# A change to a kernel

A Trainium2 kernel in raw Bass. Each change is traced through the code before it is run; then its result is given, and at the end why.

## The inputs

From the reference program:

~~~python
kernel_name = 'mk_cond_resid_d2_seqx_r4_3ade89'
~~~

The reference program's inputs, by name, type and shape:

~~~text
x: float32 [128, 64, 1024]
cond_128: float32 [128, 128]
fside_S_0: float32 [64]
L0_cond_weight: float32 [64, 16, 9]
L0_cond_c_weight: float32 [64, 128]
L1_cond_W0: float32 [128, 128]
L1_cond_b0: float32 [128]
L1_cond_W1: float32 [128, 128]
L1_cond_b1: float32 [128]
L1_cond_W2: float32 [128, 8]
L1_cond_b2: float32 [8]
L1_cond_weight: float32 [8, 64, 64, 1]
L1_cond_bias_k: float32 [8, 64]
~~~

## The kernel

This version passes the check below.

~~~python
from contextlib import ExitStack
import numpy as np
import concourse.bass as bass
from concourse import mybir
F32 = mybir.dt.float32
ALU = mybir.AluOpType
ACT = mybir.ActivationFunctionType
AX = mybir.AxisListType
P = 128
NS, C, L = 128, 64, 1024
G, TAPS, PAD = 4, 9, 4
CG = C // G
KQ = 2
CC = CG // KQ
PH = 4
NT = 3
S = 8
NU = NS // S
PR = S // 2
NP = NS // 2
H = L // 2
Q = H // 2
NJ = Q // PH
KE = 8
D = 128
XW = H + 2 * PAD
BANK = 512
RT = 4
RO = 4
CH = C // (RT * RO)
CK = 80
MLP_PARTS = {"condt": NS, "w0": D, "w1": D, "w2": KE, "b0": 1, "b1": 1, "fside": 1,
             "cw": C, "parity": 2, "pairs": NP, "turn": RO, "same": CG, "eye": P,
             "ones": P, "b2": KE}
MLP_COLS = sum(MLP_PARTS.values())
def build(nc, x, conv_w, mlp, const_w, mix_w, out):
    ctx = ExitStack()
    with ctx:
        def sb(name, shape, dt=F32):
            return ctx.enter_context(nc.sbuf_tensor(name, shape, dt))
        def ps(name, shape):
            return ctx.enter_context(nc.psum_tensor(name, shape, F32))
        def sem(name):
            return ctx.enter_context(nc.semaphore(name))
        xin = [sb(f"xin{i}", [P, CC, XW]) for i in range(2)]
        xph = [[sb(f"xph{i}{c}", [P, G, S // 2, NJ + 2, 2]) for c in range(2)] for i in range(2)]
        ycol = sb("ycol", [P, 2, S // 2, NJ // 16, PH, G, 8])
        ynat = [sb(f"ynat{i}", [P, S // 2, PH, 2, NJ, 2]) for i in range(2)]
        zout = sb("zout", [P, PR, L])
        mixt = sb("mixt", [P, C, NS])
        mixv = [sb(f"mixv{i}", [P, S, C]) for i in range(2)]
        wraw = sb("wraw", [P, NT * G + 1, C])
        wsum = wraw[:, 0:NT * G].rearrange("p (b g) c -> p b g c", b=NT)
        mlps = sb("mlps", [P, MLP_COLS])
        cut = dict(zip(MLP_PARTS, np.cumsum([0, *MLP_PARTS.values()])))
        condt, w0s, w1s, w2s, b0s, b1s, fsides, cws, parity, pairs, turn, same, eye, ones, b2s = (
            mlps[:, cut[n]:cut[n] + MLP_PARTS[n]] for n in MLP_PARTS)
        warm = sb("warm", [P, 1])
        negmax, esum, erec = sb("negmax", [P, 1]), sb("esum", [P, 1]), sb("erec", [P, 1])
        expv = sb("expv", [P, KE])
        att = sb("att", [P, RT * RO, KE])
        beta = sb("beta", [CK, NS])
        gsum = sb("gsum", [P, C])
        gsides = sb("gsides", [P, 2, C])
        gam = sb("gam", [P, NP])
        gamu = [sb(f"gamu{i}", [P, PR]) for i in range(2)]
        gprod = zout[:, 0, 0:KE * C].rearrange("p (e c) -> p e c", e=KE)
        attt = zout[:, 0, KE * C:].rearrange("p (o b) -> p o b", o=RO)
        mixw = zout[:, 1, 0:CH * P].rearrange("p (a c) -> p a c", a=CH)
        consts = zout[0:CK, 1, CH * P:]
        h1, h2 = zout[:, 2, 0:NS], zout[:, 2, NS:2 * NS]
        yps = ps("yps", [P, G * BANK])
        zps = ps("zps", [P, 4 * BANK])
        gps = zps[:, 2 * BANK:3 * BANK]
        sps = zps[:, 3 * BANK:4 * BANK]
        x_in = [sem(f"x_in{i}") for i in range(2)]
        x_first = sem("x_first")
        z_out = [sem(f"z_out{o}") for o in range(PR)]
        mlp_in, const_in, w_in, mix_in = (sem(n) for n in ("mlp_in", "const_in", "w_in", "mix_in"))
        zeroed = sem("zeroed")
        margins = sem("margins")
        turned = sem("turned")
        conv_begun, conv_done = sem("conv_begun"), sem("conv_done")
        ycol_made = sem("ycol_made")
        ynat_made = sem("ynat_made")
        mixv_made = sem("mixv_made")
        gam_mm = sem("gam_mm")
        gam_made = sem("gam_made")
        mix_begun, mix_done = sem("mix_begun"), sem("mix_done")
        z_made = sem("z_made")
        z_act, z_dve = sem("z_act"), sem("z_dve")
        last_mixes = sem("last_mixes")
        z_first = sem("z_first")
        w_sum = sem("w_sum")
        mm = sem("mm")
        act_mlp = sem("act_mlp")
        soft = sem("soft")
        beta_mm = sem("beta_mm")
        beta_made = sem("beta_made")
        const_eye = sem("const_eye")
        mix_eye = sem("mix_eye")
        const_mm = sem("const_mm")
        const_sum = sem("const_sum")
        gam_cut = sem("gam_cut")
        agg_mm = sem("agg_mm")
        agg_out = sem("agg_out")
        def x_block(u, k, t, at, n):
            return x.rearrange("(u t s) (g k c) l -> u t k (s g) c l", t=2, s=S // 2, k=KQ, c=CC)[
                bass.ds(u, 1), t, k][:, :, :, at:at + n].rearrange("u q c l -> (u q) c l")
        def x_places(slot, i, k, t, at, n):
            first = C * i + 32 * k + t
            return xin[slot][first:C * i + 32 * k + 32:2][:, :, at - H * i + PAD:at - H * i + PAD + n]
        x_from, x_to = (0, H - PAD), (H + PAD, L)
        x_cut = [i * H + Q + PAD for i in range(2)]
        def z_rows(u, o):
            return out.rearrange("(b s) c l -> b (s c) l", s=2)[bass.ds(PR * u + o, 1)].rearrange("b p l -> (b p) l")
        def z_last(i, o):
            banks = (yps, zps)[i][:, 2 * BANK * (o // 2):2 * BANK * (o // 2) + 2 * BANK]
            return banks.rearrange("p (c i q j) -> p i c q j", c=2, i=2, q=PH)[:, o % 2]
        def out_last(i, o):
            return zout[:, o, H * i:H * i + H]
        block = ctx.enter_context(nc.Block())
        @block.sync
        def _(sp):
            def load(u, slot):
                if not (isinstance(u, int) and u < 2):
                    sp.wait_ge(turned, 2 * u - 2)
                for k in range(KQ):
                    for t in range(2):
                        sp.dma_start(x_places(slot, 0, k, t, 0, H + PAD),
                                     x_block(u, k, t, 0, H + PAD)).then_inc(x_in[slot], 16)
            def store(u, o):
                sp.wait_ge(z_made, 8 * u + 2 * o + 2)
                sp.dma_start(z_rows(u, o), zout[:, o]).then_inc(z_out[o], 16)
            sp.dma_start(wraw[:], conv_w).then_inc(w_in, 16)
            for k in range(KQ):
                for t in range(2):
                    sp.dma_start(x_places(0, 0, k, t, 0, x_cut[0]), x_block(0, k, t, 0, x_cut[0])).then_inc(x_first, 16)
            sp.dma_start(mlps[:], mlp).then_inc(mlp_in, 16)
            for k in range(KQ):
                for t in range(2):
                    sp.dma_start(x_places(0, 0, k, t, x_cut[0], x_to[0] - x_cut[0]),
                                 x_block(0, k, t, x_cut[0], x_to[0] - x_cut[0])).then_inc(x_in[0], 16)
            sp.dma_start(consts, const_w).then_inc(const_in, 16)
            sp.dma_start(mixw, mix_w).then_inc(mix_in, 16)
            load(1, 1)
            load(2, 0)
            load(3, 1)
            for u in range(2):
                store(u, 0)
                store(u, 1)
                load(u + 4, u % 2)
                store(u, 2)
                store(u, 3)
            with sp.Fori(3, NU // 2) as i:
                for c in range(2):
                    store(2 * i + c - 4, 0)
                    store(2 * i + c - 4, 1)
                    load(2 * i + c, c)
                    store(2 * i + c - 4, 2)
                    store(2 * i + c - 4, 3)
            for u in range(NU - 4, NU - 1):
                for o in range(PR):
                    store(u, o)
            for o in range(PR):
                sp.wait_ge(z_first, o + 1)
                sp.dma_start(z_rows(NU - 1, o)[:, 0:H], out_last(0, o)).then_inc(z_out[o], 16)
            for o in (0, 2, 1, 3):
                sp.wait_ge((z_act, z_dve)[o // 2], o % 2 + 1)
                sp.dma_start(z_rows(NU - 1, o)[:, H:L], out_last(1, o)).then_inc(z_out[o], 16)
            for o in range(PR):
                sp.wait_ge(z_out[o], 16 * NU + 16)
        @block.gpsimd
        def _(pool):
            def matrices(u, slot):
                if not (isinstance(u, int) and u < 2):
                    pool.wait_ge(z_made, 8 * u - 8)
                nc.gpsimd.tensor_copy(mixv[slot][:], mixt[:, :, bass.ds(S * u, S)].rearrange("p c b -> p b c")
                                      ).then_inc(mixv_made, 1)
                nc.gpsimd.tensor_copy(gamu[slot][:], gam[:, bass.ds(PR * u, PR)]).then_inc(gam_cut, 1)
            nc.gpsimd.memset(warm[:], 0.0).then_inc(zeroed, 1)
            pool.wait_ge(mlp_in, 16)
            pool.wait_ge(const_in, 16)
            experts = consts[0:C].rearrange("p (e c) -> p e c", e=KE)
            nc.gpsimd.tensor_tensor(experts, experts, eye[0:C, 0:C].unsqueeze(1).broadcast_to([C, KE, C]),
                                    ALU.add).then_inc(const_eye, 1)
            pool.wait_ge(mix_in, 16)
            for a in range(CH):
                own = mixw[:, a].rearrange("p (d h g c) -> p d h g c", d=2, h=2, g=G)[:, :, :, a]
                nc.gpsimd.tensor_tensor(own, own, same.rearrange("p (h c) -> p h c", h=2).unsqueeze(1)
                                        .broadcast_to([P, 2, 2, 8]), ALU.add).then_inc(mix_eye, 1)
            pool.wait_ge(agg_out, 2 * CH)
            pool.wait_ge(gam_made, 1)
            matrices(0, 0)
            matrices(1, 1)
            with pool.Fori(1, NU // 2) as i:
                for c in range(2):
                    matrices(2 * i + c, c)
        @block.scalar
        def _(act):
            def load(u, slot):
                if not (isinstance(u, int) and u < 2):
                    act.wait_ge(turned, 2 * u - 2)
                for k in range(KQ):
                    for t in range(2):
                        act.dma_start(x_places(slot, 1, k, t, H - PAD, H + PAD),
                                      x_block(u, k, t, H - PAD, H + PAD)).then_inc(x_in[slot], 16)
            def evacuate(u, slot, o):
                if o == 0:
                    act.wait_ge(gam_cut, u + 1)
                act.wait_ge(mix_done, 4 * u + o + 1)
                if not (isinstance(u, int) and u < 1):
                    act.wait_ge(z_out[o], 16 * u)
                for c in range(2):
                    at = 2 * BANK * (o % 2) + BANK * c
                    nc.scalar.activation(
                        zout[:, o].rearrange("p (i c j q) -> p c i j q", i=2, c=2, q=PH)[:, c],
                        zps[:, at:at + BANK].rearrange("p (q i j) -> p i j q", q=PH, i=2),
                        ACT.Identity, bias=gamu[slot][:, o:o + 1]).then_inc(z_made, 1)
            def evacuate_last(i, o, made):
                if i == 0 and o == 0:
                    act.wait_ge(gam_cut, NU)
                if i == 0:
                    act.wait_ge(z_out[o], 16 * (NU - 1))
                act.wait_ge(last_mixes, 4 * i + 2 * (o // 2) + 2)
                nc.scalar.activation(out_last(i, o).rearrange("p (c j q) -> p c j q", c=2, q=PH),
                                     z_last(i, o).rearrange("p c q j -> p c j q"),
                                     ACT.Identity, bias=gamu[1][:, o:o + 1]).then_inc(made, 1)
            def gather(a, i):
                act.wait_ge(agg_mm, 4 * a + 2 * i + 2)
                at = RT * RO * a + 2 * RO * i
                nc.scalar.activation(mixt[:, at:at + 2 * RO].rearrange("p c b -> p (c b)"),
                                     zps[:, 2 * BANK * i:2 * BANK * i + 2 * BANK], ACT.Copy).then_inc(agg_out, 1)
            for k in range(KQ):
                for t in range(2):
                    act.dma_start(x_places(0, 1, k, t, x_from[1], x_cut[1] - x_from[1]),
                                  x_block(0, k, t, x_from[1], x_cut[1] - x_from[1])).then_inc(x_first, 16)
            act.wait_ge(zeroed, 1)
            nc.scalar.activation(warm[:], warm[:], ACT.Gelu)
            for k in range(KQ):
                for t in range(2):
                    act.dma_start(x_places(0, 1, k, t, x_cut[1], L - x_cut[1]),
                                  x_block(0, k, t, x_cut[1], L - x_cut[1])).then_inc(x_in[0], 16)
            act.wait_ge(mlp_in, 16)
            act.wait_ge(mm, 1)
            nc.scalar.activation(h1, sps[:, 0:NS], ACT.Gelu, bias=b0s).then_inc(act_mlp, 1)
            act.wait_ge(beta_mm, 1)
            nc.scalar.activation(beta[0:C], gps[0:C, 0:NS], ACT.Identity, bias=fsides[0:C]).then_inc(beta_made, 1)
            act.wait_ge(mm, 2)
            nc.scalar.activation(h2, sps[:, NS:2 * NS], ACT.Gelu, bias=b1s).then_inc(act_mlp, 1)
            load(1, 1)
            act.wait_ge(soft, 1)
            nc.scalar.activation(expv[:], sps[:, 2 * NS:2 * NS + KE], ACT.Exp, bias=negmax[:],
                                 accum_out=esum[:]).then_inc(act_mlp, 1)
            load(2, 0)
            act.wait_ge(gam_mm, 1)
            nc.scalar.activation(gam[:], gps[:, 0:NP], ACT.Copy).then_inc(gam_made, 1)
            for a in range(CH):
                gather(a, 0)
                gather(a, 1)
            load(3, 1)
            for u in range(2):
                for o in range(PR):
                    evacuate(u, u, o)
                    if o == 1:
                        load(u + 4, u)
            with act.Fori(3, NU // 2) as i:
                for c in range(2):
                    for o in range(PR):
                        evacuate(2 * i + c - 4, c, o)
                        if o == 1:
                            load(2 * i + c, c)
            for u in range(NU - 4, NU - 1):
                for o in range(PR):
                    evacuate(u, u % 2, o)
            for o in range(PR):
                evacuate_last(0, o, z_first)
            for o in range(2):
                evacuate_last(1, o, z_act)
        @block.vector
        def _(dve):
            def phases(u, slot, c):
                if isinstance(u, int) and u == 0:
                    if c == 0:
                        dve.wait_ge(margins, 4)
                        dve.wait_ge(x_first, 128)
                    else:
                        dve.wait_ge(x_in[0], 128)
                else:
                    if c == 0:
                        dve.wait_ge(x_in[slot], 64 * u + 128 - 64 * slot)
                    if not (isinstance(u, int) and u < 2):
                        dve.wait_ge(conv_done, 4 * u - 4)
                nc.vector.transpose(
                    xph[slot][c][:].rearrange("q g s j t -> q j s g t"),
                    xin[slot][:, :, Q * c:Q * c + Q + 2 * PH].rearrange("q c (j p) -> q j c p", p=PH)).then_inc(turned, 1)
            def y_columns(u, g):
                dve.wait_ge(conv_done, 4 * u + g + 1)
                if g == 0 and not (isinstance(u, int) and u < 1):
                    dve.wait_ge(ynat_made, 2 * u)
                nc.vector.transpose(
                    ycol[:, :, :, :, :, g].rearrange("p i s j q c -> p i (s j) q c"),
                    yps[:, 2 * BANK * (g % 2):2 * BANK * (g % 2) + 2 * BANK]).then_inc(ycol_made, 1)
            def y_natural(u, slot, i):
                if i == 0:
                    dve.wait_ge(ycol_made, 4 * u + 4)
                    if not (isinstance(u, int) and u < 2):
                        dve.wait_ge(mix_done, 4 * u - 4)
                nc.vector.transpose(
                    ynat[slot][:, :, :, i].rearrange("p s q (j i) t -> p s j q (i t)", i=16),
                    ycol[:, i].rearrange("p s j q g c -> p (s j q g c)")).then_inc(ynat_made, 1)
            for i in range(2):
                nc.vector.memset(xin[i][0:C, :, 0:PAD], 0.0).then_inc(margins, 1)
                nc.vector.memset(xin[i][C:P, :, H + PAD:], 0.0).then_inc(margins, 1)
            nc.vector.memset(beta[C:CK], 1.0).then_inc(beta_made, 1)
            dve.wait_ge(w_in, 16)
            nc.vector.tensor_tensor(wsum[:, 1], wsum[:, 1], wraw[:, NT * G:].broadcast_to([P, G, C]),
                                    ALU.add).then_inc(w_sum, 1)
            phases(0, 0, 0)
            phases(0, 0, 1)
            dve.wait_ge(mm, 3)
            nc.vector.tensor_reduce(negmax[:], sps[:, 2 * NS:2 * NS + KE], AX.X, ALU.max, negate=True).then_inc(soft, 1)
            y_columns(0, 0)
            dve.wait_ge(act_mlp, 3)
            nc.vector.reciprocal(erec[:], esum[:]).then_inc(soft, 1)
            dve.wait_ge(soft, 2)
            nc.vector.tensor_scalar(att[:], expv[:].unsqueeze(1).broadcast_to([P, RT * RO, KE]),
                                    erec[:], None, ALU.mult).then_inc(soft, 1)
            dve.wait_ge(const_mm, 1)
            nc.vector.tensor_tensor(gprod, gps.rearrange("p (e c) -> p e c", e=KE),
                                    expv[:].unsqueeze(2).broadcast_to([P, KE, C]), ALU.mult).then_inc(const_sum, 1)
            y_columns(0, 1)
            dve.wait_ge(const_sum, 1)
            nc.vector.tensor_reduce(gsum[:], gprod.rearrange("p e c -> p c e"), AX.X, ALU.add).then_inc(const_sum, 1)
            dve.wait_ge(mm, 4)
            nc.vector.tensor_tensor(attt, sps[:, 0:NS].unsqueeze(1).broadcast_to([P, RO, NS]),
                                    turn.unsqueeze(2).broadcast_to([P, RO, NS]), ALU.mult).then_inc(soft, 1)
            dve.wait_ge(const_sum, 2)
            for k in range(2):
                nc.vector.tensor_scalar(gsides[:, k], gsum[:], erec[:], parity[:, k:k + 1],
                                        ALU.mult, ALU.mult).then_inc(const_sum, 1)
            phases(1, 1, 0)
            y_columns(0, 2)
            phases(1, 1, 1)
            y_columns(0, 3)
            y_natural(0, 0, 0)
            y_natural(0, 0, 1)
            def step(u, slot, more=True):
                for g in range(G):
                    y_columns(u, g)
                    if more and g < 2:
                        phases(u + 1, 1 - slot, g)
                for i in range(2):
                    y_natural(u, slot, i)
            for u in range(1, 3):
                step(u, u % 2)
            with dve.Fori(2, NU // 2) as i:
                for c in range(2):
                    step(2 * i - 1 + c, 1 - c)
            step(NU - 1, 1, more=False)
            dve.wait_ge(gam_cut, NU)
            for o in range(2, PR):
                dve.wait_ge(z_first, PR)
                dve.wait_ge(last_mixes, 8)
                nc.vector.tensor_scalar(out_last(1, o).rearrange("p (c j q) -> p c j q", c=2, q=PH),
                                        z_last(1, o).rearrange("p c q j -> p c j q"),
                                        gamu[1][:, o:o + 1], None, ALU.add).then_inc(z_dve, 1)
        @block.tensor
        def _(pe):
            def aggregate(a):
                for r in range(RT):
                    if a > 0 and r % 2 == 0:
                        pe.wait_ge(agg_out, 2 * a - 1 + r // 2)
                    nc.tensor.matmul(zps[:, BANK * r:BANK * r + BANK], mixw[32 * r:32 * r + 32, a],
                                     attt[32 * r:32 * r + 32].rearrange("p o b -> p (o b)"),
                                     start=True, stop=True).then_inc(agg_mm, 1)
            def conv(u, slot, g, quarters=range(2)):
                if g == 0 or len(quarters) < 2:
                    pe.wait_ge(turned, 2 * u + 1 + quarters[-1])
                if not (isinstance(u, int) and u < 1 and g < 2):
                    pe.wait_ge(ycol_made, 4 * u + g - 1)
                pe.sem_inc(conv_begun, 1)
                for b in range(NT):
                    for i in range(2):
                        rows = slice(C * i, C * i + C)
                        for c in quarters:
                            at = 2 * BANK * (g % 2) + BANK * i
                            last = nc.tensor.matmul(
                                yps[C * c:C * c + C, at:at + BANK].rearrange("p (s f) -> p s f", s=S // 2),
                                wsum[rows, b, g],
                                xph[slot][c][rows, g, :, b:b + NJ].rearrange("p s j t -> p s (j t)"),
                                start=b == 0, stop=b == NT - 1)
                if quarters[-1] == 1:
                    last.then_inc(conv_done, 1)
            def mix(u, slot, o):
                if o == 0:
                    pe.wait_ge(ynat_made, 2 * u + 2)
                    pe.wait_ge(mixv_made, u + 1)
                if not (isinstance(u, int) and u < 1 and o < 2):
                    pe.wait_ge(z_made, 8 * u + 2 * o - 2)
                pe.sem_inc(mix_begun, 1)
                for c in range(2):
                    rows = slice(C * c, C * c + C)
                    at = 2 * BANK * (o % 2) + BANK * c
                    for s in range(2):
                        last = nc.tensor.matmul(
                            zps[C * s:C * s + C, at:at + BANK], mixv[slot][rows, 2 * o + s],
                            ynat[slot][rows, 2 * (o % 2) + s, :, :, :, o // 2].rearrange("p q i j -> p (q i j)"),
                            start=True, stop=True)
                last.then_inc(mix_done, 1)
            def mix_last(i, o):
                for c in range(2):
                    rows = slice(C * c, C * c + C)
                    for s in range(2):
                        last = nc.tensor.matmul(
                            z_last(i, o)[C * s:C * s + C, c], mixv[1][rows, 2 * o + s],
                            ynat[1][rows, 2 * (o % 2) + s, :, i, :, o // 2], start=True, stop=True)
                last.then_inc(last_mixes, 1)
            def step(u, slot):
                conv(u, slot, 0)
                conv(u, slot, 1)
                mix(u - 1, 1 - slot, 0)
                mix(u - 1, 1 - slot, 1)
                conv(u, slot, 2)
                conv(u, slot, 3)
                mix(u - 1, 1 - slot, 2)
                mix(u - 1, 1 - slot, 3)
            pe.wait_ge(mlp_in, 16)
            nc.tensor.matmul(sps[:, 0:NS], w0s, condt, start=True, stop=True).then_inc(mm, 1)
            nc.tensor.matmul(gps[0:C, 0:NS], cws, condt, start=True, stop=True).then_inc(beta_mm, 1)
            pe.wait_ge(w_sum, 1)
            conv(0, 0, 0, range(1))
            pe.wait_ge(act_mlp, 1)
            nc.tensor.matmul(sps[:, NS:2 * NS], w1s, h1, start=True, stop=True).then_inc(mm, 1)
            conv(0, 0, 1, range(1))
            pe.wait_ge(act_mlp, 2)
            nc.tensor.matmul(sps[:, 2 * NS:2 * NS + KE], h2, w2s, start=True, stop=False)
            nc.tensor.matmul(sps[:, 2 * NS:2 * NS + KE], ones[0:1], b2s[0:1], start=False, stop=True).then_inc(mm, 1)
            conv(0, 0, 0, range(1, 2))
            conv(0, 0, 1, range(1, 2))
            pe.wait_ge(beta_made, 2)
            pe.wait_ge(const_eye, 1)
            nc.tensor.matmul(gps, beta[:], consts, start=True, stop=True).then_inc(const_mm, 1)
            conv(0, 0, 2)
            pe.wait_ge(soft, 3)
            nc.tensor.matmul(sps[:, 0:NS], att[:].rearrange("p o e -> p (o e)"), eye,
                             start=True, stop=True).then_inc(mm, 1)
            conv(0, 0, 3)
            pe.wait_ge(const_sum, 4)
            nc.tensor.matmul(gps[:, 0:NP], gsides[:].rearrange("p s c -> p (s c)"), pairs,
                             start=True, stop=True).then_inc(gam_mm, 1)
            pe.wait_ge(soft, 4)
            pe.wait_ge(mix_eye, CH)
            pe.wait_ge(gam_made, 1)
            for a in range(CH):
                aggregate(a)
                conv(1, 1, a)
            mix(0, 0, 0)
            mix(0, 0, 1)
            conv(2, 0, 0)
            mix(0, 0, 2)
            mix(0, 0, 3)
            conv(2, 0, 1)
            mix(1, 1, 0)
            mix(1, 1, 1)
            conv(2, 0, 2)
            conv(2, 0, 3)
            mix(1, 1, 2)
            mix(1, 1, 3)
            with pe.Fori(2, NU // 2) as i:
                for c in range(2):
                    step(2 * i - 1 + c, 1 - c)
            u = NU - 1
            conv(u, 1, 0)
            conv(u, 1, 1)
            mix(u - 1, 0, 0)
            mix(u - 1, 0, 1)
            conv(u, 1, 2)
            mix(u - 1, 0, 2)
            mix(u - 1, 0, 3)
            conv(u, 1, 3)
            pe.wait_ge(mixv_made, NU)
            pe.wait_ge(ycol_made, 4 * NU)
            for i in range(2):
                pe.wait_ge(ynat_made, 2 * NU - 1 + i)
                for o in range(PR):
                    if i == 1 and o % 2 == 0:
                        pe.wait_ge(z_made, 8 * u - 2 + o)
                    mix_last(i, o)
_p = np.arange(P)
K_CH = _p // 8 % 4 * CG + _p // 32 % 2 * 8 + _p % 8
def constants():
    c_in, phase_in = _p // PH % CG, _p % PH
    m = np.arange(C)
    c_out, phase_out = m // 32 * 8 + m % 8, m // 8 % PH
    residual = (c_in[:, None] == c_out) & (phase_in[:, None] == phase_out)
    parity = np.arange(NS)[:, None] % 2 == np.arange(2)
    pairs = np.arange(NS)[:, None] // 2 == np.arange(NP)
    turn = _p[:, None] // KE % RO == np.arange(RO)
    same = _p[:, None] // KE == np.arange(CG)
    return residual.astype(np.float32)[:, None], parity, pairs, turn, same
def conv_places(w):
    w = w.reshape(G, 2, 8, CG, TAPS).transpose(3, 0, 1, 2, 4)
    at = np.zeros((2, CG, PH, NT, G, 2, PH, 8), w.dtype)
    for b in range(NT):
        for p in range(PH):
            for q in range(PH):
                if 0 <= PH * b + p - q < TAPS:
                    at[:, :, p, b, :, :, q, :] = w[..., PH * b + p - q]
    return at.reshape(P, NT * G, C)
def kernel(**inputs):
    import concourse.bacc as bacc
    from concourse.bass_utils import run_bass_kernel_spmd
    a = {n: np.asarray(v) for n, v in inputs.items()}
    residual, parity, pairs, turn, same = constants()
    mix_w = a["L1_cond_weight"].reshape(KE, CH, RT, RO, C).transpose(2, 3, 0, 1, 4).reshape(P, CH, C)[:, :, K_CH]
    const_w = np.zeros((CK, KE * C), np.float32)
    const_w[:C] = a["L1_cond_weight"].reshape(KE * C, C).T
    const_w[C] = a["L1_cond_bias_k"].reshape(-1)
    mlp = np.zeros((P, MLP_COLS), np.float32)
    at = 0
    for name, v in {
            "condt": a["cond_128"].T, "w0": a["L1_cond_W0"], "w1": a["L1_cond_W1"], "w2": a["L1_cond_W2"],
            "b0": a["L1_cond_b0"][:, None], "b1": a["L1_cond_b1"][:, None], "fside": a["fside_S_0"][:, None],
            "cw": a["L0_cond_c_weight"].T, "parity": parity, "pairs": pairs, "turn": turn, "same": same,
            "eye": np.eye(P), "ones": np.ones((1, P)), "b2": a["L1_cond_b2"][None]}.items():
        mlp[:len(v), at:at + MLP_PARTS[name]] = v
        at += MLP_PARTS[name]
    arrays = {
        "x": a["x"], "conv_w": np.concatenate([conv_places(a["L0_cond_weight"]), residual], 1), "mlp": mlp,
        "const_w": const_w, "mix_w": mix_w,
    }
    arrays = {f"in_{n}": np.ascontiguousarray(v) for n, v in arrays.items()}
    nc = bacc.Bacc("TRN2", target_bir_lowering=False, num_devices=1)
    args = [nc.dram_tensor(n, v.shape, mybir.dt.from_np(v.dtype), kind="ExternalInput").ap() for n, v in arrays.items()]
    args.append(nc.dram_tensor("out", (NS, C, L), F32, kind="ExternalOutput").ap())
    build(nc, *args)
    r = run_bass_kernel_spmd(nc, [arrays], core_ids=[0])
    return r.results[0]["out"]
~~~

## The check

Each version is built for the chip and then run in the instruction-level simulator with its race detector on. The run must end, and the outputs must be finite and agree with the reference within bounds. A version can fail by a data race, a semaphore race, a deadlock, NaN or inf, wrong values, a read of memory that it has not written, or a refusal by the build. The simulator fills memory that was never written with NaN and refuses most reads of bytes that still belong to an earlier tile. The race detector takes semaphore waits and drains, with what follows from them, as order. Queue order serves between TensorE's matmuls and transposes, except in the row-tile case below; on another engine it does not order a compute instruction's write after an earlier compute instruction's read, whatever the distance. It also counts as data races, when nothing orders them, two engines on one PSUM bank and 32-partition quadrant, reads included; two matmuls from different row tiles of one tiling mode into one bank and quadrant; and two Pool instructions in which different Q7 cores both read or both write the same 16 partitions, the cores being counted from each operand's start partition. A wait on an engine's compute instruction covers its earlier compute instructions. Most reads of SBUF or PSUM bytes last written under another tensor's name are refused, padding included.

## Change 1, to the kernel above

~~~diff
--- before.py
+++ after.py
@@ -100,6 +100,7 @@
         const_eye = sem("const_eye")
         mix_eye = sem("mix_eye")
         const_mm = sem("const_mm")
+        const_out = sem("const_out")
         const_sum = sem("const_sum")
         gam_cut = sem("gam_cut")
         agg_mm = sem("agg_mm")
@@ -132,11 +133,10 @@
             def store(u, o):
                 sp.wait_ge(z_made, 8 * u + 2 * o + 2)
                 sp.dma_start(z_rows(u, o), zout[:, o]).then_inc(z_out[o], 16)
-            sp.dma_start(wraw[:], conv_w).then_inc(w_in, 16)
             for k in range(KQ):
                 for t in range(2):
                     sp.dma_start(x_places(0, 0, k, t, 0, x_cut[0]), x_block(0, k, t, 0, x_cut[0])).then_inc(x_first, 16)
-            sp.dma_start(mlps[:], mlp).then_inc(mlp_in, 16)
+            sp.dma_start(wraw[:], conv_w).then_inc(w_in, 16)
             for k in range(KQ):
                 for t in range(2):
                     sp.dma_start(x_places(0, 0, k, t, x_cut[0], x_to[0] - x_cut[0]),
@@ -175,8 +175,12 @@
             def matrices(u, slot):
                 if not (isinstance(u, int) and u < 2):
                     pool.wait_ge(z_made, 8 * u - 8)
+                if isinstance(u, int) and u == 0:
+                    pool.wait_ge(agg_out, 2 * CH)
                 nc.gpsimd.tensor_copy(mixv[slot][:], mixt[:, :, bass.ds(S * u, S)].rearrange("p c b -> p b c")
                                       ).then_inc(mixv_made, 1)
+                if isinstance(u, int) and u == 0:
+                    pool.wait_ge(gam_made, 1)
                 nc.gpsimd.tensor_copy(gamu[slot][:], gam[:, bass.ds(PR * u, PR)]).then_inc(gam_cut, 1)
             nc.gpsimd.memset(warm[:], 0.0).then_inc(zeroed, 1)
             pool.wait_ge(mlp_in, 16)
@@ -189,8 +193,19 @@
                 own = mixw[:, a].rearrange("p (d h g c) -> p d h g c", d=2, h=2, g=G)[:, :, :, a]
                 nc.gpsimd.tensor_tensor(own, own, same.rearrange("p (h c) -> p h c", h=2).unsqueeze(1)
                                         .broadcast_to([P, 2, 2, 8]), ALU.add).then_inc(mix_eye, 1)
-            pool.wait_ge(agg_out, 2 * CH)
-            pool.wait_ge(gam_made, 1)
+            pool.wait_ge(const_out, 1)
+            pool.wait_ge(soft, 2)
+            nc.gpsimd.tensor_tensor(gprod, gprod, expv[:].unsqueeze(2).broadcast_to([P, KE, C]),
+                                    ALU.mult).then_inc(const_sum, 1)
+            pool.wait_ge(const_sum, 1)
+            for n in (4, 2, 1):
+                if n < 4:
+                    pool.wait_ge(const_sum, 6 // n - 1)
+                nc.gpsimd.tensor_tensor(gprod[:, 0:n], gprod[:, 0:n], gprod[:, n:2 * n], ALU.add).then_inc(const_sum, 1)
+            pool.wait_ge(const_sum, 4)
+            for k in range(2):
+                nc.gpsimd.tensor_scalar(gsides[:, k], gprod[:, 0], erec[:], parity[:, k:k + 1],
+                                        ALU.mult, ALU.mult).then_inc(const_sum, 1)
             matrices(0, 0)
             matrices(1, 1)
             with pool.Fori(1, NU // 2) as i:
@@ -235,12 +250,14 @@
                 for t in range(2):
                     act.dma_start(x_places(0, 1, k, t, x_from[1], x_cut[1] - x_from[1]),
                                   x_block(0, k, t, x_from[1], x_cut[1] - x_from[1])).then_inc(x_first, 16)
-            act.wait_ge(zeroed, 1)
-            nc.scalar.activation(warm[:], warm[:], ACT.Gelu)
             for k in range(KQ):
                 for t in range(2):
                     act.dma_start(x_places(0, 1, k, t, x_cut[1], L - x_cut[1]),
                                   x_block(0, k, t, x_cut[1], L - x_cut[1])).then_inc(x_in[0], 16)
+            act.dma_start(mlps[:], mlp).then_inc(mlp_in, 16)
+            load(1, 1)
+            act.wait_ge(zeroed, 1)
+            nc.scalar.activation(warm[:], warm[:], ACT.Gelu)
             act.wait_ge(mlp_in, 16)
             act.wait_ge(mm, 1)
             nc.scalar.activation(h1, sps[:, 0:NS], ACT.Gelu, bias=b0s).then_inc(act_mlp, 1)
@@ -248,16 +265,17 @@
             nc.scalar.activation(beta[0:C], gps[0:C, 0:NS], ACT.Identity, bias=fsides[0:C]).then_inc(beta_made, 1)
             act.wait_ge(mm, 2)
             nc.scalar.activation(h2, sps[:, NS:2 * NS], ACT.Gelu, bias=b1s).then_inc(act_mlp, 1)
-            load(1, 1)
             act.wait_ge(soft, 1)
             nc.scalar.activation(expv[:], sps[:, 2 * NS:2 * NS + KE], ACT.Exp, bias=negmax[:],
                                  accum_out=esum[:]).then_inc(act_mlp, 1)
+            act.wait_ge(const_mm, 1)
+            nc.scalar.activation(gprod.rearrange("p e c -> p (e c)"), gps, ACT.Copy).then_inc(const_out, 1)
             load(2, 0)
-            act.wait_ge(gam_mm, 1)
-            nc.scalar.activation(gam[:], gps[:, 0:NP], ACT.Copy).then_inc(gam_made, 1)
             for a in range(CH):
                 gather(a, 0)
                 gather(a, 1)
+            act.wait_ge(gam_mm, 1)
+            nc.scalar.activation(gam[:], gps[:, 0:NP], ACT.Copy).then_inc(gam_made, 1)
             load(3, 1)
             for u in range(2):
                 for o in range(PR):
@@ -313,34 +331,25 @@
                 nc.vector.memset(xin[i][0:C, :, 0:PAD], 0.0).then_inc(margins, 1)
                 nc.vector.memset(xin[i][C:P, :, H + PAD:], 0.0).then_inc(margins, 1)
             nc.vector.memset(beta[C:CK], 1.0).then_inc(beta_made, 1)
+            phases(0, 0, 0)
             dve.wait_ge(w_in, 16)
             nc.vector.tensor_tensor(wsum[:, 1], wsum[:, 1], wraw[:, NT * G:].broadcast_to([P, G, C]),
                                     ALU.add).then_inc(w_sum, 1)
-            phases(0, 0, 0)
             phases(0, 0, 1)
+            y_columns(0, 0)
             dve.wait_ge(mm, 3)
             nc.vector.tensor_reduce(negmax[:], sps[:, 2 * NS:2 * NS + KE], AX.X, ALU.max, negate=True).then_inc(soft, 1)
-            y_columns(0, 0)
+            y_columns(0, 1)
             dve.wait_ge(act_mlp, 3)
             nc.vector.reciprocal(erec[:], esum[:]).then_inc(soft, 1)
             dve.wait_ge(soft, 2)
             nc.vector.tensor_scalar(att[:], expv[:].unsqueeze(1).broadcast_to([P, RT * RO, KE]),
                                     erec[:], None, ALU.mult).then_inc(soft, 1)
-            dve.wait_ge(const_mm, 1)
-            nc.vector.tensor_tensor(gprod, gps.rearrange("p (e c) -> p e c", e=KE),
-                                    expv[:].unsqueeze(2).broadcast_to([P, KE, C]), ALU.mult).then_inc(const_sum, 1)
-            y_columns(0, 1)
-            dve.wait_ge(const_sum, 1)
-            nc.vector.tensor_reduce(gsum[:], gprod.rearrange("p e c -> p c e"), AX.X, ALU.add).then_inc(const_sum, 1)
+            y_columns(0, 2)
             dve.wait_ge(mm, 4)
             nc.vector.tensor_tensor(attt, sps[:, 0:NS].unsqueeze(1).broadcast_to([P, RO, NS]),
                                     turn.unsqueeze(2).broadcast_to([P, RO, NS]), ALU.mult).then_inc(soft, 1)
-            dve.wait_ge(const_sum, 2)
-            for k in range(2):
-                nc.vector.tensor_scalar(gsides[:, k], gsum[:], erec[:], parity[:, k:k + 1],
-                                        ALU.mult, ALU.mult).then_inc(const_sum, 1)
             phases(1, 1, 0)
-            y_columns(0, 2)
             phases(1, 1, 1)
             y_columns(0, 3)
             y_natural(0, 0, 0)
@@ -425,37 +434,38 @@
                 conv(u, slot, 3)
                 mix(u - 1, 1 - slot, 2)
                 mix(u - 1, 1 - slot, 3)
+            pe.wait_ge(w_sum, 1)
+            conv(0, 0, 0, range(1))
             pe.wait_ge(mlp_in, 16)
             nc.tensor.matmul(sps[:, 0:NS], w0s, condt, start=True, stop=True).then_inc(mm, 1)
             nc.tensor.matmul(gps[0:C, 0:NS], cws, condt, start=True, stop=True).then_inc(beta_mm, 1)
-            pe.wait_ge(w_sum, 1)
-            conv(0, 0, 0, range(1))
+            conv(0, 0, 0, range(1, 2))
             pe.wait_ge(act_mlp, 1)
             nc.tensor.matmul(sps[:, NS:2 * NS], w1s, h1, start=True, stop=True).then_inc(mm, 1)
-            conv(0, 0, 1, range(1))
+            conv(0, 0, 1)
             pe.wait_ge(act_mlp, 2)
             nc.tensor.matmul(sps[:, 2 * NS:2 * NS + KE], h2, w2s, start=True, stop=False)
             nc.tensor.matmul(sps[:, 2 * NS:2 * NS + KE], ones[0:1], b2s[0:1], start=False, stop=True).then_inc(mm, 1)
-            conv(0, 0, 0, range(1, 2))
-            conv(0, 0, 1, range(1, 2))
+            conv(0, 0, 2)
             pe.wait_ge(beta_made, 2)
             pe.wait_ge(const_eye, 1)
             nc.tensor.matmul(gps, beta[:], consts, start=True, stop=True).then_inc(const_mm, 1)
-            conv(0, 0, 2)
             pe.wait_ge(soft, 3)
             nc.tensor.matmul(sps[:, 0:NS], att[:].rearrange("p o e -> p (o e)"), eye,
                              start=True, stop=True).then_inc(mm, 1)
             conv(0, 0, 3)
-            pe.wait_ge(const_sum, 4)
-            nc.tensor.matmul(gps[:, 0:NP], gsides[:].rearrange("p s c -> p (s c)"), pairs,
-                             start=True, stop=True).then_inc(gam_mm, 1)
             pe.wait_ge(soft, 4)
+            pe.wait_ge(const_out, 1)
             pe.wait_ge(mix_eye, CH)
-            pe.wait_ge(gam_made, 1)
             for a in range(CH):
                 aggregate(a)
                 conv(1, 1, a)
+            pe.wait_ge(agg_out, 2 * CH)
+            pe.wait_ge(const_sum, 6)
+            nc.tensor.matmul(gps[:, 0:NP], gsides[:].rearrange("p s c -> p (s c)"), pairs,
+                             start=True, stop=True).then_inc(gam_mm, 1)
             mix(0, 0, 0)
+            pe.wait_ge(gam_made, 1)
             mix(0, 0, 1)
             conv(2, 0, 0)
             mix(0, 0, 2)
@@ -471,14 +481,10 @@
                 for c in range(2):
                     step(2 * i - 1 + c, 1 - c)
             u = NU - 1
-            conv(u, 1, 0)
-            conv(u, 1, 1)
-            mix(u - 1, 0, 0)
-            mix(u - 1, 0, 1)
-            conv(u, 1, 2)
-            mix(u - 1, 0, 2)
-            mix(u - 1, 0, 3)
-            conv(u, 1, 3)
+            for g in range(G):
+                conv(u, 1, g)
+            for o in range(PR):
+                mix(u - 1, 0, o)
             pe.wait_ge(mixv_made, NU)
             pe.wait_ge(ycol_made, 4 * NU)
             for i in range(2):
~~~

### Trace

1. Hunks in order.
 - Semaphore `const_out` is added.
 - SP: the `wraw` load moves behind four `x_first` loads, and the `mlps` load leaves SP.
 - Pool: `matrices(0, 0)` now holds the `agg_out` and `gam_made` waits. A new block multiplies `gprod` by `expv`, folds it in halves, and forms `gsides`, with all increments on `const_sum`.
 - ACT: `mlps` and `load(1, 1)` are issued early, and the warm Gelu comes later. ACT copies `gps` (zps bank 2) to `gprod` with `const_out`. The `gam` copy moves behind the gathers.
 - DVE: `phases(0, 0, 0)` precedes `w_sum`, the `y_columns` calls shift, and the `gprod`, `gsum` and `gsides` work is removed.
 - PE: the opening is reordered, the aggregates wait on `const_out`, and the `gam` matmul moves behind them with `const_sum` 6. `mix(0, 0, 1)` follows a `gam_made` wait.
 - PE tail: four convs, then four mixes.

2. Input loads. `x_first` gets 4 DMAs from SP and 4 from ACT, which is 8 x 16 = 128, matching `dve.wait_ge(x_first, 128)`. `x_in[0]` also reaches 128 for the first unit. `mlp_in` gets one 16 from ACT. The Trainium skill's DMA page says only the full 16 means that all data landed, and each waiter asks for 16. ACT issues the `mlps` load before it waits for it, so nothing blocks there.

3. Does the early ACT `load(1, 1)` meet the margin memsets of `xin[1]`? ACT writes partitions 64 to 127, columns 508 - 512 + 4 = 0 up to 516. The memset there covers columns 516 to 519. SP's half writes partitions 0 to 63 from column 4, and that memset covers columns 0 to 3. The ranges are disjoint. `phases(1, 1, 0)` waits for 64 + 128 - 64 = 128, which is 8 DMAs.

4. PE opening. `conv(0, 0, 0, range(1))` waits for `w_sum` 1 and `turned` 1, and DVE reaches both with no need of PE. `range(1, 2)` waits for `turned` 2 and raises `conv_done` to 1. `conv(0, 0, 1)` has no wait of its own, but `turned` 2 was already passed; `conv_done` becomes 2. `conv(0, 0, 2)` waits for `ycol_made` 1, which comes from `y_columns(0, 0)` after `conv_done` 1. `conv(0, 0, 3)` waits for `ycol_made` 2, from `y_columns(0, 1)`.
 Row tile i writes bank i of each pair, so no two row tiles share a bank.

5. Softmax chain. `mm` 1, `act_mlp` 1, `mm` 2 and `act_mlp` 2 lead to the third group, `mm` 3. DVE is past `y_columns(0, 0)` by then and raises `soft` to 1. The Exp gives `act_mlp` 3. `y_columns(0, 1)` needs `conv_done` 2, already made. `soft` becomes 2, then 3. The `att` transpose waits for `soft` 3 and gives `mm` 4. DVE first runs `y_columns(0, 2)`, which needs `conv_done` 3, made earlier. `attt` then gives `soft` 4. No cycle appears here.

6. `gps` bank. The expert matmul waits for `beta_made` 2, which covers ACT's read of the first `gps` contents. ACT waits for `const_mm` 1 and copies all 512 columns into `gprod`, which is `zout[:, 0, 0:512]`; `attt` begins at 512. `aggregate(0)` with r = 2 overwrites `gps` only after `const_out` 1. The `sps` bank is overwritten by r = 3 after `soft` 4, behind DVE's read. No bank is shared by two engines without order.

7. Pool operands. The first multiply reads `gprod` after `const_out` 1, `expv` after `soft` 2 (itself after `act_mlp` 3), and `erec` likewise. All of these are SBUF, so the rule that GpSimd cannot touch PSUM is kept. The `tensor_scalar` takes two fp32 [P, 1] scalars of one dtype. `gsum` loses its users and is neither read nor written.

8. `const_sum`, now raised by Pool alone. Does each wait have its increments before it?
 - The multiply raises it to 1, and `pool.wait_ge(const_sum, 1)` passes.
 - n = 4: `if n < 4` is false, and the add of slots 0 to 3 with 4 to 7 raises it to 2.
 - n = 2: the wait is 6 // 2 - 1 = 2 and is met; the add raises it to 3.
 - n = 1: the wait is 6 // 1 - 1 = 5, while the count is 3. The instructions that would raise it to 4, 5 and 6 are this iteration's own add and the two `tensor_scalar`s, all behind this wait on the same queue.
 Does another engine supply the missing two? The DVE increments on `const_sum` are all deleted by the diff (multiply, reduce and two `gsides`). ACT and PE have none. The count stays at 3.

9. Consequence. Pool stops before `gsides` and before `matrices(0, 0)`. PE runs the aggregates and `conv(1, 1, a)`, passes `agg_out` 8, then stands at `pe.wait_ge(const_sum, 6)`. ACT finishes its gathers and stands at `gam_mm` 1. SP's first store waits for `z_made` 2, which never comes. DVE starves on later `conv_done`. No engine can release another.

10. Remaining places. After the last gather the `gam` matmul would use bank 2 behind `agg_out` 8, and `mix(0, 0, 1)` writes banks 2 and 3 behind `gam_made` 1. `mix(0, 0, 0)` uses banks 0 and 1 and needs `mixv_made` 1, which no longer needs `gam_made`. ACT overwrites `zout[:, 0]` only after `gam_cut` 1, behind Pool's reads of `gprod`.
 In the tail, `conv(63 // 4 = 15, 1, 2)` waits for `ycol_made` 61. That needs `ynat_made` 30 and in turn `mix_done` 52, the mixes of unit 12, issued long before. No cycle appears.

11. Weighing. The accesses before the stop are ordered by steps 3 to 7. The wait for 5 with only 3 increments available is met on every schedule, in the prologue, before any output is stored. The forecast is a hang at Pool's last fold.

Verdict before the run: it deadlocks (chance of passing: 2 in 100).

### Result

The version deadlocked.

~~~text
DeadlockException: Deadlock detected!
simulate(): machine quiescent with 17 timeline(s) still parked — deadlock:
  Core 0: PL waits for an instruction of its own.
  The program has branches, so an instruction said to be still to come may never run.
  Core 0: PL is stuck at I-315 (TensorTensor, kernel.py:204): const_sum (Sem138) is 3 and must be >= 5. PL I-315 (TensorTensor, kernel.py:204) would add 1, but PL is stuck at it; 2
~~~

## Trying a fix

Step 8 already found this fault. The message's `const_sum` at 3 with 5 required, at Pool's I-315, is the n = 1 add behind `6 // n - 1`. Step 8's count calls for thresholds 2 and 3 at n = 2 and 1, which `4 - n` supplies.

~~~diff
--- before.py
+++ after.py
@@ -201,5 +201,5 @@
             for n in (4, 2, 1):
                 if n < 4:
-                    pool.wait_ge(const_sum, 6 // n - 1)
+                    pool.wait_ge(const_sum, 4 - n)
                 nc.gpsimd.tensor_tensor(gprod[:, 0:n], gprod[:, 0:n], gprod[:, n:2 * n], ALU.add).then_inc(const_sum, 1)
             pool.wait_ge(const_sum, 4)
~~~

With `4 - n`, the last fold waits for 3, raises `const_sum` to 4, and the two `gsides` writes bring it to the 6 that PE awaits. Each fold still waits for the preceding one. The remaining risk is a fault hidden behind the stop: the late `gam` matmul, the mixes behind it or the reordered tail. Their banks and counts, followed through, are ordered and reachable, so a pass is likely. Chance of passing: 90 in 100.

The patched version passed the check.

The pass confirms that the prologue gets past Pool's last fold, and that the late `gam` matmul, the later mixes and the tail come through the simulator; the patched version was not run on a chip. The patch cures the fault: the n = 1 fold waits for exactly the increments before it. It adds no order beyond that and gives up no part of the change. `gsum` stays allocated though unused, which is harmless.

## Why change 1 failed

The rule comes from the code and the message: an engine cannot pass a wait that its own later instructions must satisfy. Before the change DVE held this chain, with waits written as plain counts, `const_sum` 1 and 2, each behind the instruction on the same queue that raised it.

A chip run would likely hang too (not run): the Trainium skill's hang page names an unsatisfiable semaphore wait as a usual kernel-level cause.

The trace in hindsight. The trace's forecast was right. Step 8 decided it, and the run bears out its count and its finding that no other engine raises `const_sum`.

One derivation is false. Step 10 writes "63 // 4 = 15" for the last unit, but no 63 belongs there: `NU = NS // S` is 128 // 8 = 16, and `u = NU - 1` is 15. The values drawn from it hold: `ycol_made` 61, `ynat_made` 30, `mix_done` 52. Step 7 also lists `erec` among what the first multiply reads; the two `tensor_scalar`s read it, later on the same queue and behind the same wait for `soft` 2, so the order it claims holds.

The failing run does not settle the later mixes and tail of step 10; the patched version, which keeps those lines, came through the simulator.

To carry over. When semaphore waits are computed from a loop variable, evaluate the expression for every trip, the last included. Compare each value with the increments that can come before that wait: those issued earlier on the same engine, and those that other engines can make without waiting for what stands behind it.
